# A change to a kernel

A Trainium2 kernel in raw Bass. Each change is traced through the code before it is run; then its result is given, and at the end why.

## The inputs

From the reference program:

~~~python
kernel_name = 'mk_hybrid_d1_jaxref_r4_d22c1f'
~~~

The reference program's inputs, by name, type and shape:

~~~text
L0_attn_a_x: float32 [4, 2048, 256]
L0_attn_a_W_q: float32 [256, 256]
L0_attn_a_W_k: float32 [256, 256]
L0_attn_a_W_v: float32 [256, 256]
L0_attn_a_W_o: float32 [256, 256]
L0_attn_a_b_o: float32 [256]
L0_attn_b_time_decay: float32 [256]
L0_attn_b_time_mix_k: float32 [256]
L0_attn_b_time_mix_v: float32 [256]
L0_attn_b_time_mix_r: float32 [256]
L0_attn_b_Wk: float32 [256, 256]
L0_attn_b_Wv: float32 [256, 256]
L0_attn_b_Wr: float32 [256, 256]
L0_attn_b_Wo: float32 [256, 256]
L0_ffn_W_exp: float32 [256, 1024]
L0_ffn_b_exp: float32 [1024]
L0_ffn_up_weights: float32 [10, 512, 2, 2]
L0_ffn_up_bias: float32 [1024]
L0_ffn_down_weights: float32 [10, 512, 2, 2]
L0_ffn_W_con: float32 [1024, 256]
L0_ffn_b_con: float32 [256]
L0_ffn_down_bias: float32 [256]
~~~

## The kernel

This version passes the check below. Parts that the changes do not touch are left out, as marked.

~~~python
from contextlib import ExitStack
import concourse.bass as bass
from concourse import mybir
F32 = mybir.dt.float32
BF16 = mybir.dt.bfloat16
F32R = mybir.dt.float32r
ALU = mybir.AluOpType
ACT = mybir.ActivationFunctionType
AX = mybir.AxisListType
P = 128
BATCH, SEQ, D = 4, 2048, 256
HEADS, HD = 16, 16
HID = 1024
STAGES = 10
CT = D // P
HT = HID // P
BLK = 512
TT = BLK // P
BPS = SEQ // BLK
NBLK = BATCH * BPS
EPS = 1e-5
GH = 4
HG = HEADS // GH
UNITS = BATCH * HG
KB = SEQ // P
GROUPS = SEQ // BLK
SCALE = float(HD) ** -0.5
NEG = -1e30
LOWEST = -3e38
Q_PART = [0, 0, 1]
K_PART = [0, 1, 0]
PROD = HD * len(Q_PART)
ROWS = PROD + 2
HALF = P // 2
HALVES = ((0, 0), (0, 1), (1, 0))
# ... lines 36 to 42 stand in the diff
    PIECE_AT = 2
    def __init__(self):
        self.tiles = []
        self.plan = {}
        self.round_of_tile = []
        self.first = {}
        self.masked_before = []
        rounds = 0
        masked = 0
        for g in range(GROUPS):
            self.first[g] = len(self.tiles)
            for kb in range(4 * g + 1):
                kind = "full" if kb < 4 * g else "diag"
                for p in range(2):
                    self.tiles.append((kind, g, p, kb))
                    self.round_of_tile.append(rounds + 1)
                    masked += kind == "diag"
                last = len(self.tiles) - 1
                late = 2 + (kind == "diag") + (kb == 0)
                self.add("pv", last + late, (g, kind, kb, last - 1, rounds, masked))
                rounds += 1
            for p in range(2):
                self.tiles.append(("wedge", g, p, 4 * g + 1))
                self.round_of_tile.append(rounds + 1)
                masked += 1
            last = len(self.tiles) - 1
            self.add("pv", last + 3, (g, "wedge", 4 * g + 1, last - 1, rounds, masked))
            rounds += 1
            self.tiles.append(("corner", g, 0, 4 * g + 2))
            self.round_of_tile.append(rounds + 1)
            masked += 1
# ... lines 74 to 82 stand in the diff
        self.peaks = []
        for g in range(GROUPS):
            for p in range(2):
                for qb in range(TT):
                    for j in range(g):
                        self.peaks.append(("full", g, p, qb, j))
            for p in range(2):
                self.peaks.append(("whole", g, p, 3, g))
            for p in range(2):
                self.peaks.append(("mixed", g, p, 0, g))
# ... lines 93 to 101 stand in the diff
        self.add("values", 3 - self.n, ())
        self.banks = 2 * self.n
        self.lap = -(-2 * self.banks // self.RING) * self.RING
    def add(self, kind, step, what):
        self.plan.setdefault(kind, []).append((step, what))
    def due(self, kind, step, u, before=True, after=True):
        for rel in (-1, 0, 1):
            if (rel < 0 and not before) or (rel > 0 and not after):
                continue
            for s, what in self.plan[kind]:
                if s == step - rel * self.n:
                    yield (u + rel, rel) + what
    def peak_due(self, step, u, after=True):
        j = step + self.LEAD
        if j < self.n:
            yield u, 0, j
        elif after:
            yield u + 1, 1, j - self.n
    def place(self, z, s, par):
        return (self.banks * z + 2 * s + par) % self.RING
    def freed(self, u, z, s, par):
        i = self.banks * z + 2 * s + par
        at = i - self.RING + 1
        if i < self.RING:
            back = self.lap + i - self.RING
            while back >= 2 * self.banks:
                back -= self.RING
            at = back + 1 - 2 * self.banks
        return self.banks * (u - z) + at
ST = Steps()
def wait(eng, sem, value):
    if isinstance(value, int) and value <= 0:
        return
    eng.wait_ge(sem, value)
def apart(eng):
    eng.nop(nofuse=True)
class Shared:
    pass
LOW = 7
HIGH = STAGES - LOW
def consts_phase(nc, k, w):
    with ExitStack() as ctx:
        sb = lambda n, s, d=F32: ctx.enter_context(nc.sbuf_tensor(n, s, d))
        ps = lambda n, s, d=F32: ctx.enter_context(nc.psum_tensor(n, s, d))
        sem = lambda n: ctx.enter_context(nc.semaphore(n))
        row = sb("butterfly_row", [1, 2, 2 * HID])
        up_w = sb("up_stage", [P, 2, 2 * HID])
        down_w = sb("down_stage", [P, LOW, 2 * HID])
        high_w = sb("high_weights", [P, 2, HIGH, HT // 2, 4])
# ... lines 151 to 162 left out
        rows = sb("bias_rows", [1, 3, D])
        up_matrix = sb("up_matrix", [P, CT, HID])
        down_matrix = sb("down_matrix", [P, HT, D])
        bank = ps("c_bank", [P, 8, 512])
# ... lines 167 to 203 left out
        def _(sp):
            for n in range(LOW):
                if n >= 2:
                    sp.wait_ge(spread, n - 1)
                sp.dma_start(row[:, n % 2], w.up_weights[n].rearrange("(o k) r c -> o (k r c)", o=1))\
                    .then_inc(row_loaded[n % 2], 16)
            for i, m in enumerate((w.b_o, w.b_con, w.down_bias)):
                sp.dma_start(rows[:, i], m.rearrange("(o n) -> o n", o=1)).then_inc(rows_loaded, 16)
# ... lines 212 to 226 left out
        def _(pool):
            pool.memset(k.ident[:], 0.0).then_inc(ident_step, 1)
            pool.wait_ge(ident_step, 1)
            pool.affine_select(out=k.ident[:], in_=k.ident[:], compare_op=ALU.not_equal, fill=1.0, base=0,
                               pattern=[[-1, P]], channel_multiplier=1).then_inc(ident_step, 1)
            for n in range(LOW):
# ... lines 233 to 235 left out
                pool.partition_broadcast(up_w[:, n % 2], row[:, n % 2]).then_inc(spread, 1)
            pool.wait_ge(ident_step, 2)
            pool.tensor_copy(k.ident_b[:], k.ident[:]).then_inc(made, 1)
            pool.memset(k.minus_half[:], -0.5).then_inc(made, 1)
            pool.wait_ge(rows_loaded, 3 * 16)
            pool.tensor_tensor(rows[:, 1], rows[:, 1], rows[:, 2], ALU.add).then_inc(rows_added, 1)
            pool.wait_ge(rows_added, 1)
            pool.partition_broadcast(k.row_bias[:, 0, :], rows[:, 0]).then_inc(made, 1)
            pool.partition_broadcast(k.row_bias[:, 1, :], rows[:, 1]).then_inc(made, 1)
            pool.wait_ge(made, 4)
        @block.vector
        def _(dve):
            count = [0]
            def high_stages(which, x, stages, base):
                for m, stage in enumerate(stages):
                    src, dst = x[m % 2], x[(m + 1) % 2]
                    for n in range(PAIRS):
                        a, b = pair(stage, n)
                        for r, out in enumerate((a, b)):
                            rc = 2 * r + 1 if which == 0 else 2 + r
                            wide = D + 1 if which == 0 else D
                            dve.wait_ge(high_scaled, base + (m * PAIRS + n) * 2 + r + 1)
                            dve.scalar_tensor_tensor(
                                dst[:, out, 0:wide], src[:, b, 0:wide],
                                high_w[:, which, stage - LOW, n, rc:rc + 1], scaled[:, 2 * n + r, 0:wide],
                                ALU.mult, ALU.add).then_inc(high_done, 1)
                    dve.wait_ge(high_done, base + (m + 1) * PAIRS * 2)
            def low_stages(which, out):
# ... lines 264 to 267 left out
                for m in range(LOW):
# ... lines 269 to 281 left out
                    shape = [P, 2, HID // 2 // s, s]
                    for c in range(2):
                        part = weights[:, :, c] if which == 0 else weights[:, c]
                        half = v[:, c].unsqueeze(1).broadcast_to(shape)
                        dve.tensor_tensor(product[:, c].rearrange("p (r b s) -> p r b s", r=2, s=s), part, half,
# ... lines 287 to 289 left out
                    dve.tensor_tensor(o, product[:, 0].rearrange("p (r b s) -> p r b s", r=2, s=s),
                                      product[:, 1].rearrange("p (r b s) -> p r b s", r=2, s=s),
                                      ALU.add).then_inc(low_stage, 1)
# ... lines 293 to 299 left out
            dve.tensor_tensor(k.hidden_bias[:], up_x[HIGH % 2][:, :, D], up_bias[:], ALU.add).then_inc(bias_ready, 1)
            dve.wait_ge(bias_ready, 1)
        @block.scalar
        def _(act):
# ... lines 304 to 329 left out
            for t in range(2):
                act.wait_ge(turned, t + 1)
                act.activation(exp_cols[:, 4 * t:4 * t + 4, 0:D],
                               bank[:, 2 * t:2 * t + 2, :].rearrange("p b (t n) -> p (b t) n", n=D),
                               ACT.Copy).then_inc(exp_copied, 1)
            for i, dst in enumerate((k.w_r, wo_t)):
                act.wait_ge(turned, 3)
                act.activation(dst[:], bank[:, 4 + i].rearrange("p (a n) -> p a n", a=CT), ACT.Copy)\
                    .then_inc(square_copied, 1)
            act.wait_ge(composed, 1)
            act.activation(k.w_vo[:], bank[:, 6].rearrange("p (a n) -> p a n", a=CT), ACT.Copy).then_inc(vo_copied, 1)
# ... lines 341 to 344 left out
            for t in range(HT):
                act.wait_ge(applied, t + 1)
                act.activation(up_x[0][:, t], bank[:, t, 0:D + 1], ACT.Copy).then_inc(up_copied, 1)
# ... lines 348 to 358 left out
            for t in range(4):
                act.wait_ge(down_applied, t + 1)
                act.activation(down_matrix[:, 2 * t:2 * t + 2], bank[:, t].rearrange("p (t n) -> p t n", n=D),
                               ACT.Copy).then_inc(down_copied, 1)
            for c in range(CT):
                act.wait_ge(up_turned, c + 1)
                act.activation(up_matrix[:, c], bank[:, 4 + 2 * c:6 + 2 * c].rearrange("p b n -> p (b n)"),
# ... lines 366 to 369 left out
        def _(pe):
            pe.wait_ge(ident_step, 2)
            pe.wait_ge(exp_loaded, 2 * 16)
            for t in range(HT):
                for c in range(CT):
                    ins = pe.transpose(bank[:, t // 2, (t % 2) * D + c * P:(t % 2) * D + (c + 1) * P],
# ... lines 376 to 379 left out
            for i in range(2):
                for a in range(CT):
                    for b in range(CT):
                        ins = pe.transpose(bank[:, 4 + i, b * D + a * P:b * D + (a + 1) * P],
# ... lines 384 to 386 left out
            for h in range(CT):
                for m in range(CT):
                    ins = pe.matmul(bank[:, 6, h * D:(h + 1) * D], square[:, 2, m, h * P:(h + 1) * P],
# ... lines 390 to 394 left out
            for t in range(HT):
                pe.matmul(bank[:, t, 0:D + 1], low_up[:, t * P:(t + 1) * P], exp_cols[:, t], start=True, stop=True)\
# ... lines 397 to 400 left out
            for t in range(HT):
                ins = pe.matmul(bank[:, t // 2, (t % 2) * D:(t % 2 + 1) * D], low_down[:, t * P:(t + 1) * P],
# ... lines 403 to 406 left out
            for c in range(CT):
                for t in range(HT):
                    ins = pe.transpose(bank[:, 4 + 2 * c + t // 4, (t % 4) * P:(t % 4 + 1) * P],
                                       up_x[HIGH % 2][:, t, c * P:(c + 1) * P], k.ident[:])
                ins.then_inc(up_turned, 1)
def project_phase(nc, k, w):
    with ExitStack() as ctx:
        sb = lambda n, s, d=F32: ctx.enter_context(nc.sbuf_tensor(n, s, d))
# ... lines 415 to 494 left out
        def _(pool):
            def inverse_std(b, j):
# ... lines 497 to 500 left out
                pool.tensor_scalar(var_eps[:, z], mean_var[:, z, :, 1], EPS, None, ALU.add).then_inc(eps_added, 1)
# ... lines 502 to 567 left out
        def _(act):
# ... lines 569 to 575 left out
            def body(b, j):
# ... lines 577 to 586 left out
                for g in range(HG):
                    act.activation(
                        k.v_all[:, b * HG + g, TT * j:TT * j + TT, :] if isinstance(b, int) else
                        k.v_all[:, bass.ds(b * HG + g, 1), TT * j:TT * j + TT, :].rearrange("p u t d -> p (u t) d"),
                        p_v[:, :, g * GH * HD:(g + 1) * GH * HD], ACT.Copy).then_inc(v_copied, 1)
            act.wait_ge(w_loaded, 3 * 16)
            for c in range(CT):
                act.activation(w_half[0][:, c], w_raw[:, c], ACT.Copy).then_inc(w_high, 1)
            turn(0, 0)
            sequences(act, body)
        @block.tensor
        def _(pe):
            def turn(b, j):
                t = b * BPS + j
                z = j % 2
                wait(pe, xn_done, TT * (t + 1))
                wait(pe, xt_low, CT * t)
                for c in range(CT):
                    for a in range(TT):
                        ins = pe.transpose(p_turn[:, c, a * P:(a + 1) * P], xn[:, z, a, c * P:(c + 1) * P],
                                           k.ident[:])
                ins.then_inc(turned, 1)
            def body(b, j):
                t = b * BPS + j
                z = j % 2
                if not is_last(b, j):
                    turn(b, j + 1) if j + 1 < BPS else turn(b + 1, 0)
                wait(pe, xt_low, CT * (t + 1))
                for m in range(2 * CT):
                    wait(pe, part2, 4 * (t - 1) + m + 1) if not (isinstance(t, int) and t < 1) else None
                    for c in range(CT):
                        for l, r in HALVES:
                            ins = pe.matmul(p_qk[:, m], w_half[l][:, c, m * P:(m + 1) * P], xt[r][:, z, c],
                                            start=(c == 0 and l + r == 0), stop=(c == CT - 1 and l == 1))
                    ins.then_inc(qk_done, 1)
                wait(pe, v_copied, HG * t)
                for a in range(TT):
                    for c in range(CT):
                        for l, r in HALVES:
                            ins = pe.matmul(p_v[:, a], xt[l][:, z, c, a * P:(a + 1) * P], w_half[r][:, c, 2 * D:],
                                            start=(c == 0 and l + r == 0), stop=(c == CT - 1 and l == 1))
                ins.then_inc(v_done, 1)
            turn(0, 0)
            pe.wait_ge(w_low, CT)
            sequences(pe, body)
def attention_phase(nc, k):
    with ExitStack() as ctx:
        sb = lambda n, s, d=F32: ctx.enter_context(nc.sbuf_tensor(n, s, d))
        ps = lambda n, s, d=F32: ctx.enter_context(nc.psum_tensor(n, s, d))
        sem = lambda n: ctx.enter_context(nc.semaphore(n))
        q_op = [sb(f"q_op{z}", [P, 2, SEQ], F32R) for z in range(2)]
# ... lines 638 to 651 stand in the diff
        p_s = ps("p_score", [P, ST.RING, BLK])
        p_m = ps("p_peak", [P, 4, BLK])
        p_o = ps("p_out", [P, BLK])
        loaded = [sem(f"b_loaded{z}") for z in range(2)]
        ones_made = sem("b_ones_made")
        ones_set = sem("b_ones_set")
        values_ready = sem("b_values_ready")
        score_ready = sem("b_score_ready")
        prob_ready = sem("b_prob_ready")
        prob_masked = sem("b_prob_masked")
        round_done = sem("b_round_done")
        peak_ready = sem("b_peak_ready")
        peak_taken = sem("b_peak_taken")
        max_ready = sem("b_max_ready")
        split_step = sem("b_split_step")
        turn_done = sem("b_turn_done")
        shift_sent = [sem(f"b_shift_sent{i}") for i in range(2)]
        o_copied = sem("b_o_copied")
        ctx_stored = [sem(f"b_ctx_stored{i}") for i in range(2)]
        sums_spread = [sem(f"b_sums_spread{i}") for i in range(2)]
        inv_ready = sem("b_inv_ready")
# ... lines 673 to 679 stand in the diff
            for z in range(2):
                for s in range(N):
                    step(z, z, s, z > 0, True)
            with eng.Fori(1, UNITS // 2 - 1) as i:
                for z in range(2):
                    for s in range(N):
                        step(2 * i + z, z, s, True, True)
# ... lines 687 to 693 stand in the diff
        @block.sync
        def _(sp):
            def load(u, z, i):
                dst, src, p = [(t, s, parts) for t, s, parts in ((q_op, k.q_parts, Q_PART), (k_op, k.k_parts, K_PART))][i % 2]
                i, par = i // 4, i // 2 % 2
                sp.dma_start(dst[z][par * HALF + i * HD:par * HALF + (i + 1) * HD, :, :].bitcast(F32),
                             src[u // 2, p[i], z * HALF:(z + 1) * HALF]
                             .rearrange("(p a r) s -> a r p s", p=2, a=2)[par]).then_inc(loaded[z], 16)
            for i in range(ST.PIECES):
                load(0, 0, i)
            sp.wait_ge(ones_made, 1)
            for z in range(2):
                for par in range(2):
                    sp.dma_start(k_op[z][par * HALF + PROD:par * HALF + ROWS].rearrange("r p (n s) -> r (p n) s", s=BLK)
                                 .bitcast(F32),
                                 ones[:].unsqueeze(1).broadcast_to([2, 2 * SEQ // BLK, BLK])).then_inc(ones_set, 16)
            def step(u, z, s, before, after):
                for v, rel, i in ST.due("load", s, u, False, after):
                    wait(sp, score_ready, 2 * N * (v - 1) + 2 * s + 1)
                    apart(sp)
                    if i == 0:
                        wait(sp, peak_ready, N * (v - 1))
                        apart(sp)
                    load(v, (z + rel) % 2, i)
                for v, rel, g in ST.due("shift_send", s, u, before, after):
                    y = (z + rel) % 2
                    wait(sp, turn_done, G * v + g + 1)
                    apart(sp)
                    for par in range(2):
# ... lines 723 to 733 stand in the diff
                    sp.dma_start(k.ctx[v, g], o_t[:, g % 2]).then_inc(ctx_stored[g % 2], 16)
                    wait(sp, inv_ready, G * v + g - 1)
                    apart(sp)
                    sp.dma_start(sums[:, g % 2], o_t[HD::2 * HD, g % 2]).then_inc(sums_spread[g % 2], 16)
                for v, rel, g in ST.due("inv_store", s, u, before, after):
                    wait(sp, inv_ready, G * v + g + 1)
                    apart(sp)
                    sp.dma_start(k.inv[v, g], inv_sums[:, g % 2]).then_inc(inv_stored[g % 2], 16)
            units(sp, step)
            for i in range(2):
                sp.wait_ge(ctx_stored[i], 16 * G // 2 * UNITS)
                sp.wait_ge(inv_stored[i], 16 * G // 2 * UNITS)
        @block.gpsimd
        def _(pool):
# ... lines 748 to 756 stand in the diff
                wait(pool, round_done, ST.rounds * (v - 1))
                apart(pool)
                src = k.v_all[:, v] if isinstance(v, int) else \
                    k.v_all[:, bass.ds(v, 1)].rearrange("p u t d -> p (u t) d")
                pool.tensor_copy(v_op[z][:, :, :, 0:HD], src.rearrange("p t (h d) -> p t h d", h=GH))\
                    .then_inc(values_ready, 1)
            values(0, 0)
            def mask(i, kind):
                slot = prob[:, i % ST.PBUF].rearrange("p b n -> p (b n)").rearrange("p (x w) -> p x w", w=P)
                for part in {"diag": (slot[:, 0::4],), "wedge": (slot[:, 0:4:3], slot[:, 4:8:3]),
                             "corner": (slot[:, 0::2],)}[kind]:
                    ins = pool.affine_select(out=part, in_=part, compare_op=ALU.is_ge, fill=0.0, base=0,
                                             pattern=[[0, part.shape[1]], [1, P]], channel_multiplier=-1)
                return ins
            def step(u, z, s, before, after):
                for v, rel in ST.due("values", s, u, False, after):
                    values(v, (z + rel) % 2)
                if 0 <= s < N and ST.tiles[s][0] != "full":
                    wait(pool, prob_ready, 2 * (N * u + s + 1))
                    apart(pool)
                    mask(s + N * z, ST.tiles[s][0]).then_inc(prob_masked, 1)
                for v, rel, g, _ in ST.due("shift_max", s, u, before, after):
                    c = (G * v + g) * 6
                    wait(pool, max_ready, G * v + g + 1)
                    wait(pool, turn_done, G * v + g)
                    apart(pool)
                    pool.tensor_scalar(big[:], neg_max[:], 4097.0, None, ALU.mult).then_inc(split_step, 1)
                    wait(pool, split_step, c + 1)
                    pool.tensor_tensor(big_rest[:], big[:], neg_max[:], ALU.subtract).then_inc(split_step, 1)
                    wait(pool, split_step, c + 2)
                    apart(pool)
                    high = shift_cols[:, :, :, 0].rearrange("q e p (a c) -> q e p c a", c=2)
                    low = shift_cols[:, :, :, 1].rearrange("q e p (a c) -> q e p c a", c=2)
                    for e in range(2):
                        head = lambda t: t[:, e::2].rearrange("q p (c a) -> q p c a", a=2)
                        pool.tensor_tensor(high[:, e], head(big), head(big_rest), ALU.subtract).then_inc(split_step, 1)
                        wait(pool, split_step, c + 3 + 2 * e)
                        pool.tensor_tensor(low[:, e], head(neg_max), high[:, e], ALU.subtract).then_inc(split_step, 1)
            units(pool, step)
        @block.vector
        def _(dve):
            def peak(v, j):
                kind, g, p, qb, key = ST.peaks[j]
                wait(dve, peak_ready, N * v + j + 1)
                tile = p_m[:, j % 2 * 2:j % 2 * 2 + 2, :]
                first = WINDOW[qb] * SLOTS
                if kind in ("full", "whole"):
                    at = first + (0 if kind == "whole" else key if qb == 0 else 3 + key)
                    dve.tensor_reduce(part_max[:, g, 2 * p:2 * p + 2, at], tile, AX.X, ALU.max)\
                        .then_inc(peak_taken, 1)
                elif kind == "mixed":
                    dve.tensor_reduce(part_max[:, g, 2 * p:2 * p + 2, SLOTS - 1:SLOTS + 3],
                                      tile.rearrange("p b (x w) -> p b x w", w=P), AX.X, ALU.max)\
                        .then_inc(peak_taken, 1)
                else:
                    dve.tensor_reduce(part_max[:, g, :, first:first + 2].rearrange("q (p a) x -> q a p x", p=2),
                                      tile.rearrange("q b (p x w) -> q b p x w", p=2, w=P), AX.X, ALU.max)\
                        .then_inc(peak_taken, 1)
            def step(u, z, s, before, after):
                for v, _, j in ST.peak_due(s, u, after):
                    peak(v, j)
                for v, rel, g, done in ST.due("shift_max", s, u, before, after):
                    wait(dve, peak_taken, N * v + done)
                    wait(dve, split_step, 6 * (G * v + g))
                    dve.tensor_reduce(neg_max[:], part_max[:, g].rearrange("p h (w x) -> p h w x", x=SLOTS),
                                      AX.X, ALU.max, negate=True).then_inc(max_ready, 1)
                for v, rel, g in ST.due("shift_turn", s, u, before, after):
                    wait(dve, split_step, 6 * (G * v + g + 1))
# ... lines 825 to 831 stand in the diff
                    dve.reciprocal(inv_sums[:, g % 2], sums[:, g % 2]).then_inc(inv_ready, 1)
            dve.wait_ge(ones_made, 2)
            units(dve, step)
        @block.scalar
        def _(act):
            def step(u, z, s, before, after):
                if 0 <= s < N:
                    i = s + N * z
                    for par in range(2):
                        wait(act, score_ready, 2 * (N * u + s) + par + 1)
                        if par == 0 and not (isinstance(u, int) and u == 0 and s < ST.PBUF):
                            if s >= ST.PBUF:
                                wait(act, round_done, ST.rounds * u + ST.round_of_tile[s - ST.PBUF])
                            else:
                                wait(act, round_done, ST.rounds * (u - 1) + ST.round_of_tile[s - ST.PBUF + N])
                        act.activation(prob[:, i % ST.PBUF, par, :], p_s[:, ST.place(z, s, par)], ACT.Exp, scale=SCALE)\
                            .then_inc(prob_ready, 1)
                for v, rel, g, rounds in ST.due("o_copy", s, u, before, after):
                    wait(act, round_done, ST.rounds * v + rounds)
                    wait(act, ctx_stored[g % 2], 16 * ((G // 2) * v + g // 2))
                    wait(act, sums_spread[g % 2], 16 * ((G // 2) * v + g // 2))
                    act.activation(o_t[:, g % 2], p_o[:], ACT.Copy).then_inc(o_copied, 1)
# ... lines 854 to 860 stand in the diff
                if ST.first[g] == s and par == 0:
                    y = g % 2
                    wait(pe, shift_sent[y], 16 * SENDS * ((G // 2) * u + g // 2 + 1))
                wait(pe, prob_ready, ST.freed(u, z, s, par))
                out = p_s[:, ST.place(z, s, par)]
                def product(at, p, kb, q0, n):
                    return pe.matmul(out[:, at:at + n], k_op[z][half(par, ROWS), p, kb * P:(kb + 1) * P],
                                     q_op[z][half(par, ROWS), p, q0:q0 + n], start=True, stop=True)
                q0 = g * BLK
                if kind in ("full", "diag"):
                    last = product(0, p, kb, q0, BLK)
                elif kind == "wedge":
                    product(0, p, kb, q0 + P, 3 * P)
                    last = product(3 * P, p, kb + 2, q0 + 3 * P, P)
                else:
                    product(0, 0, kb, q0 + 2 * P, 2 * P)
                    last = product(2 * P, 1, kb, q0 + 2 * P, 2 * P)
                last.then_inc(score_ready, 1)
            def peak_mask(v, y, j):
                kind, g, p, qb, key = ST.peaks[j]
# ... lines 881 to 897 stand in the diff
                def product(at, p, qb, key, n, start):
                    q0 = g * BLK + qb * P
                    return pe.matmul(bank[:, at:at + n], q_op[y][half(par, PROD), p, q0:q0 + P],
                                     k_op[y][half(par, PROD), p, key:key + n], start=start, stop=True,
                                     skip_group_check=True)
                if kind == "full":
                    last = product(0, p, qb, key * BLK, BLK, True)
                elif kind == "whole":
                    last = product(0, p, qb, key * BLK, BLK, False)
                elif kind == "mixed":
                    product(0, p, 0, key * BLK, P, False)
                    last = product(P, p, 2, key * BLK, 3 * P, False)
                else:
                    product(0, 0, 1, key * BLK, 2 * P, False)
                    last = product(2 * P, 1, 1, key * BLK, 2 * P, False)
                return last
            def values_product(v, y, g, kind, kb, first, rounds, masked):
                if kb == 0:
                    wait(pe, o_copied, G * v + g)
                    if g == 0:
                        wait(pe, values_ready, v + 1)
                def product(h, kb, q0, slot, at, n, start, stop):
                    return pe.matmul(p_o[32 * h:32 * h + 2 * HD, q0:q0 + n], v_op[y][:, kb, h, :],
                                     prob[:, slot, h % 2, at:at + n], start=start, stop=stop,
                                     tile_position=(0, 32 * h), skip_group_check=True)
                slot = [(first + N * y + p) % ST.PBUF for p in range(2)]
                if kind == "full":
                    wait(pe, prob_ready, 2 * (N * v + first + 2))
                else:
                    wait(pe, prob_masked, ST.masked * v + masked)
                for h in range(GH):
                    if kind in ("full", "diag"):
                        last = product(h, kb, 0, slot[h // 2], 0, BLK, kb == 0, False)
                    elif kind == "wedge":
                        last = product(h, kb, P, slot[h // 2], 0, 3 * P, False, False)
                    else:
                        last = product(h, kb, 2 * P, slot[0], h // 2 * 2 * P, 2 * P, False, True)
                if kind == "wedge":
                    for h in range(GH):
                        last = product(h, kb + 2, 3 * P, slot[h // 2], 3 * P, P, False, False)
                last.then_inc(round_done, 1)
            def step(u, z, s, before, after):
                peaks = [(v, (z + rel) % 2, j) for v, rel, j in ST.peak_due(s, u, after)]
                for v, y, j in peaks:
                    peak_mask(v, y, j)
                if 0 <= s < N:
# ... lines 944 to 955 stand in the diff
    norms = (1,) if first else (0, 1)
    RAW = 4
    with ExitStack() as ctx:
        sb = lambda n, s, d=F32: ctx.enter_context(nc.sbuf_tensor(f"{name}_{n}", s, d))
        ps = lambda n, s, d=F32: ctx.enter_context(nc.psum_tensor(f"{name}_{n}", s, d))
        sem = lambda n: ctx.enter_context(nc.semaphore(f"{name}_{n}"))
        x_in = sb("x_in", [P, 2 if first else 1, TT, D])
        if not first:
            side = sb("side", [P, 2, TT, D])
        a_t = sb("a_t", [P, CT, BLK], F32R if first else F32)
        if first:
            num = sb("num", [P, 2, CT, BLK])
            inv = sb("inv", [P, CT, BLK])
            a_low = sb("a_low", [P, CT, BLK], F32R)
            wo_half = [sb(f"wo_half{i}", [P, CT, D], F32R) for i in range(2)]
        else:
            state = sb("state", [P, CT, 1 + BLK])
            diff = sb("diff", [P, CT, BLK])
            gate = diff[:].rearrange("p c n -> p (c n)").rearrange("p (a n) -> p a n", a=TT)
            v_in = sb("v_in", [P, CT, BLK])
            r_in = sb("r_in", [P, CT, BLK])
        x_mid = sb("x_mid", [P, 2, TT, D])
        x_bias = sb("x_bias", [P, 2, TT, D])
        xn = sb("xn", [P, TT, D])
        x_t = [sb(f"x_t{i}", [P, CT, BLK], F32R) for i in range(2)]
        hidden = [sb(f"hidden{i}", [P, HT, BLK], F32R) for i in range(2)]
        gelu = sb("gelu", [P, RAW, BLK])
        stats = sb("stats", [P, 2, TT, 6])
        mean_var = sb("mean_var", [P, 2, TT, 2])
        var_eps = sb("var_eps", [P, 2, TT])
        rstd = sb("rstd", [P, 2, TT])
        p_turn = ps("turn", [P, CT, BLK])
        p_h = ps("h", [P, 2, BLK])
        p_y = ps("y", [P, TT, D])
        p_w = ps("w", [P, TT, D])
        p_wide = p_w[:].rearrange("p a n -> p (a n)").rearrange("p (c n) -> p c n", c=CT)
        p_layer = p_w if first else p_turn[:].rearrange("p c n -> p (c n)").rearrange("p (a n) -> p a n", a=TT)
        if not first:
            turn_a = sem("turn_a")
        copied_a = sem("copied_a")
        turn_b = sem("turn_b")
        copied_b = sem("copied_b")
        h_ready = sem("h_ready")
        low_b = sem("low_b")
        gelu_done = sem("gelu_done")
        h_high = sem("h_high")
        h_low = sem("h_low")
        w_ready = sem("w_ready")
# ... lines 1004 to 1023 left out
        else:
# ... lines 1025 to 1030 left out
            mixed = sem("mixed")
# ... lines 1032 to 1064 left out
        def _(sp):
            def load(b, j):
# ... lines 1067 to 1078 left out
                for g in range(HG):
                    rows = slice((g % 2) * HALF, (g % 2 + 1) * HALF)
                    sp.dma_start(num[rows, z, g // 2], k.ctx[b * HG + g, j].rearrange("(h v r) s -> v h r s", h=GH, v=2)[0])\
                        .then_inc(side_loaded[z], 16)
                    sp.dma_start(inv[rows, g // 2],
                                 k.inv[b * HG + g, j].rearrange("(h x) y -> h (x y)", h=GH).unsqueeze(1)
                                 .broadcast_to([GH, HD, BLK])).then_inc(side_loaded[z], 16)
# ... lines 1086 to 1098 left out
        def _(pool):
            def inverse_std(i, t):
                wait(pool, stats_done[i], TT * (t + 1))
                apart(pool)
                pool.tensor_scalar(var_eps[:, i], mean_var[:, i, :, 1], EPS, None, ALU.add).then_inc(eps_added[i], 1)
# ... lines 1104 to 1111 left out
            def body(b, j):
# ... lines 1113 to 1115 left out
                if first:
# ... lines 1117 to 1119 left out
                    for a in range(TT):
                        ins = pool.tensor_tensor(x_in[:, z, a], x_in[:, z, a], k.row_bias[:, 0], ALU.add)
                    ins.then_inc(biased, 1)
                elif after:
# ... lines 1124 to 1126 left out
                for a in range(TT):
                    ins = pool.tensor_tensor(x_bias[:, z, a], x_mid[:, z, a], k.row_bias[:, 1], ALU.add)
# ... lines 1129 to 1135 left out
        def _(dve):
# ... lines 1137 to 1152 left out
            def decay_sum(b, j, step):
                t = b * BPS + j
                if step == 0:
# ... lines 1156 to 1161 left out
                    for c in range(CT):
                        dve.tensor_tensor_scan(state[:, c, 1:BLK + 1],
                                               k.channel[:, 4, c:c + 1].broadcast_to([P, BLK]), a_t[:, c],
                                               state[:, c, 0:1], ALU.mult, ALU.add).then_inc(summed, 1)
                elif step == 1:
# ... lines 1167 to 1170 left out
                else:
# ... lines 1172 to 1174 left out
                    for c in range(CT):
                        ins = dve.scalar_tensor_tensor(out[:, c], diff[:, c], k.channel[:, m, c:c + 1],
                                                       state[:, c, 0:BLK], ALU.mult, ALU.add)
                    ins.then_inc(mixed, 1)
# ... lines 1179 to 1199 left out
            def front(b, j):
# ... lines 1201 to 1204 left out
                if first:
                    wait(dve, biased, t + 1)
                    for a in range(2):
                        ins = dve.tensor_tensor(x_mid[:, z, 2 * a:2 * a + 2], p_w[:, 2 * a:2 * a + 2],
                                                x_in[:, z, 2 * a:2 * a + 2], ALU.add)
                    ins.then_inc(w_read, 1)
                else:
# ... lines 1212 to 1217 left out
                    ins = dve.tensor_tensor(x_mid[:, z], gate, resident(t), ALU.add)
# ... lines 1219 to 1233 left out
            def back(b, j):
# ... lines 1235 to 1241 left out
                for a in range(2):
                    ins = dve.tensor_tensor(out[:, 2 * a:2 * a + 2], p_y[:, 2 * a:2 * a + 2],
                                            x_bias[:, z, 2 * a:2 * a + 2], ALU.add)
# ... lines 1245 to 1278 left out
        def _(act):
# ... lines 1280 to 1297 left out
            def gate_of(b, j):
                if not first:
                    t = b * BPS + j
                    wait(act, r_ready, t + 1)
                    wait(act, mixed, 2 * t + 2)
# ... lines 1303 to 1338 left out
        def _(pe):
# ... lines 1340 to 1364 left out
            def gate_product(b, j):
                if not first:
                    t = b * BPS + j
                    wait(pe, copied_a, t + 1)
                    wait(pe, mixed, 2 * t + 1)
                    rows_product(p_w, r_in, k.w_r).then_inc(r_ready, 1)
            def layer_product(b, j):
# ... lines 1372 to 1384 left out
                else:
                    wait(pe, low_b, CT * t)
                    wait(pe, mixed, 2 * t + 2)
# ... lines 1388 to 1430 left out
def hybrid_block(nc, w):
    k = Shared()
    k.q_parts = nc.dram_tensor("q_parts", (UNITS // 2, 2, P, SEQ), F32, kind="Internal").ap()
    k.k_parts = nc.dram_tensor("k_parts", (UNITS // 2, 2, P, SEQ), F32, kind="Internal").ap()
    k.ctx = nc.dram_tensor("ctx", (UNITS, GROUPS, P, BLK), F32, kind="Internal").ap()
    k.inv = nc.dram_tensor("inv", (UNITS, GROUPS, P, GH * BLK // P), F32, kind="Internal").ap()
    k.up_dram = nc.dram_tensor("up_matrix_dram", (P, CT, HID), F32, kind="Internal").ap()
    k.down_dram = nc.dram_tensor("down_matrix_dram", (P, HT, D), F32, kind="Internal").ap()
    with ExitStack() as ctx:
        sb = lambda n, s, d=F32: ctx.enter_context(nc.sbuf_tensor(n, s, d))
        k.ident = sb("ident", [P, P])
        k.ident_b = sb("ident_b", [P, P], BF16)
# ... lines 1443 to 1451 left out
        with nc.sbuf_tensor("v_all", [P, UNITS, KB, GH * HD], F32) as v_all:
# ... lines 1453 to 1469 left out
def kernel(**inputs):
# ... lines 1471 to 1477 left out
    for name, short in _INS.items():
        a = _np.ascontiguousarray(inputs[name])
        arrays[f"in_{name}"] = a
        args[short] = nc.dram_tensor(f"in_{name}", a.shape, _mybir.dt.from_np(a.dtype), kind="ExternalInput").ap()
    out = nc.dram_tensor("out_0", (BATCH, SEQ, D), _mybir.dt.float32, kind="ExternalOutput").ap()
# ... lines 1483 to 1485 left out
~~~

## The check

Each version is built for the chip and then run in the instruction-level simulator with its race detector on. The run must end, and the outputs must be finite and agree with the reference within bounds. A version can fail by a data race, a semaphore race, a deadlock, NaN or inf, wrong values, a read of memory that it has not written, or a refusal by the build. The simulator fills memory that was never written with NaN and refuses most reads of bytes that still belong to an earlier tile. The race detector takes semaphore waits and drains, with what follows from them, as order. Queue order serves between TensorE's matmuls and transposes, except in the row-tile case below; on another engine it does not order a compute instruction's write after an earlier compute instruction's read, whatever the distance. It also counts as data races, when nothing orders them, two engines on one PSUM bank and 32-partition quadrant, reads included; two matmuls from different row tiles of one tiling mode into one bank and quadrant; and two Pool instructions in which different Q7 cores both read or both write the same 16 partitions, the cores being counted from each operand's start partition. A wait on an engine's compute instruction covers its earlier compute instructions. Most reads of SBUF or PSUM bytes last written under another tensor's name are refused, padding included.

## Change 1, to the kernel above

~~~diff
--- before.py
+++ after.py
@@ -36,7 +36,7 @@
 WINDOW = {0: 0, 2: 1, 1: 2, 3: 3}
 SLOTS = 8
 class Steps:
-    LEAD = 38
+    LEAD = 46
     RING = 3
     PBUF = 8
     PIECES = 12
@@ -74,9 +74,9 @@
             c = len(self.tiles) - 1
             self.add("pv", c + 3, (g, "corner", 4 * g + 2, c, rounds, masked))
             rounds += 1
-            self.add("o_copy", c + 3, (g, rounds))
-            self.add("ctx_store", c + 3, (g,))
-            self.add("inv_store", c + 7, (g,))
+            self.add("o_copy", c + 4, (g, rounds))
+            self.add("ctx_store", c + 5, (g,))
+            self.add("inv_store", c + 16, (g,))
         self.n = len(self.tiles)
         self.rounds = rounds
         self.masked = masked
@@ -93,9 +93,9 @@
             self.peaks.append(("halves", g, 0, 1, g))
             s = len(self.peaks) - 1 - self.LEAD
             self.add("shift_max", s + 1, (g, len(self.peaks)))
-            self.add("shift_turn", s + 3, (g,))
-            self.add("shift_send", s + 3, (g,))
-            assert s + 7 < self.first[g]
+            self.add("shift_turn", s + 4, (g,))
+            self.add("shift_send", s + 4, (g,))
+            assert s + 16 <= self.first[g]
         assert len(self.peaks) == self.n and self.n % 4 == 0
         for i in range(self.PIECES):
             self.add("load", self.PIECE_AT * (i + 1) - self.n, (i,))
@@ -638,14 +638,15 @@
         k_op = [sb(f"k_op{z}", [P, 2, SEQ], F32R) for z in range(2)]
         v_op = [sb(f"v_op{z}", [P, KB, GH, 2 * HD]) for z in range(2)]
         prob = sb("prob", [P, ST.PBUF, 2, BLK])
-        above = sb("above", [P, 2, P], BF16)
+        above = sb("above", [P, 2, 2, P], BF16)
+        pick = sb("pick", [P, 2, P], BF16)
         ones = sb("ones", [2, BLK])
         part_max = sb("part_max", [P, GROUPS, GH, TT * SLOTS])
         neg_max = sb("neg_max", [P, GH, TT])
         big = sb("big", [P, GH, TT])
         big_rest = sb("big_rest", [P, GH, TT])
         shift_cols = sb("shift_cols", [P, 2, 2, 2, TT])
-        shift_turned = sb("shift_turned", [P, 32])
+        shift_turned = sb("shift_turned", [32, 4, 32])
         o_t = sb("o_t", [P, 2, BLK])
         sums = sb("sums", [P, 2, GH * BLK // P])
         inv_sums = sb("inv_sums", [P, 2, GH * BLK // P])
@@ -673,7 +674,7 @@
         inv_stored = [sem(f"b_inv_stored{i}") for i in range(2)]
         block = ctx.enter_context(nc.Block())
         N, G = ST.n, GROUPS
-        SENDS = GH * 4
+        SENDS = GH
         def units(eng, step):
             for s in range(-ST.LEAD, 0):
                 step(0, 0, s, False, False)
@@ -687,7 +688,7 @@
             for z in range(2):
                 for s in range(N):
                     step(UNITS - 2 + z, z, s, True, z == 0)
-            for s in range(N, N + 8):
+            for s in range(N, N + 17):
                 step(UNITS - 1, 1, s, False, False)
         def half(par, n):
             return slice(par * HALF, par * HALF + n)
@@ -723,11 +724,10 @@
                         rows = slice(par * HALF + PROD, par * HALF + ROWS)
                         for p in range(2):
                             at = (2 * par + p) * 8
-                            for b in range(4):
-                                sp.dma_start(q_op[y][rows, p, g * BLK:(g + 1) * BLK]
-                                             .rearrange("r (a b q) -> r b a q", a=TT, b=4)[:, b].bitcast(F32),
-                                             shift_turned[32 * b + at:32 * b + at + 8, :])\
-                                    .then_inc(shift_sent[g % 2], 16)
+                            sp.dma_start(q_op[y][rows, p, g * BLK:(g + 1) * BLK]
+                                         .rearrange("r (a q) -> r a q", a=TT).bitcast(F32),
+                                         shift_turned[at:at + 8].rearrange("c b q -> c (b q)"))\
+                                .then_inc(shift_sent[g % 2], 16)
                 for v, rel, g in ST.due("ctx_store", s, u, before, after):
                     wait(sp, o_copied, G * v + g + 1)
                     apart(sp)
@@ -748,9 +748,18 @@
             pool.memset(ones[:], 1.0).then_inc(ones_made, 1)
             pool.memset(part_max[:], LOWEST).then_inc(ones_made, 1)
             pool.memset(above[:], 0.0).then_inc(ones_made, 1)
-            pool.wait_ge(ones_made, 3)
-            pool.affine_select(out=above[:], in_=above[:], compare_op=ALU.is_ge, fill=NEG, base=0,
-                               pattern=[[0, 2], [-1, P]], channel_multiplier=1).then_inc(ones_made, 1)
+            pool.memset(pick[:], 0.0).then_inc(ones_made, 1)
+            pool.wait_ge(ones_made, 4)
+            for par in range(2):
+                for r in range(2):
+                    row = r * HALF - par * HALF
+                    pool.affine_select(out=above[half(par, HALF), r], in_=above[half(par, HALF), r],
+                                       compare_op=ALU.is_ge, fill=NEG, base=row + par * HALF,
+                                       pattern=[[0, 2], [-1, P]], channel_multiplier=1).then_inc(ones_made, 1)
+                    pool.affine_select(out=pick[half(par, HALF), r], in_=pick[half(par, HALF), r],
+                                       compare_op=ALU.not_equal, fill=1.0, base=row + par * HALF,
+                                       pattern=[[-1, P]], channel_multiplier=1).then_inc(ones_made, 1)
+            pool.wait_ge(ones_made, 12)
             for z in range(2):
                 pool.memset(v_op[z][:, :, :, HD:2 * HD], 1.0).then_inc(ones_made, 1)
             def values(v, z):
@@ -825,7 +834,10 @@
                     if not (isinstance(v, int) and (v, g) == (0, 0)):
                         y = (g - 1) % 2
                         wait(dve, shift_sent[y], 16 * SENDS * ((G // 2) * v + (g + 1 if y == 0 else g) // 2))
-                    dve.transpose(shift_turned[:], shift_cols[:].rearrange("q e p r a -> q (e p r a)")).then_inc(turn_done, 1)
+                    for b in range(4):
+                        last = dve.transpose(shift_turned[:, b], shift_cols[32 * b:32 * b + 32]
+                                             .rearrange("q e p r a -> q (e p r a)"))
+                    last.then_inc(turn_done, 1)
                 for v, rel, g in ST.due("inv_store", s, u, before, after):
                     wait(dve, sums_spread[g % 2], 16 * ((G // 2) * v + g // 2 + 1))
                     wait(dve, inv_stored[g % 2], 16 * ((G // 2) * v + g // 2))
@@ -854,7 +866,7 @@
             units(act, step)
         @block.tensor
         def _(pe):
-            pe.wait_ge(ones_made, 6)
+            pe.wait_ge(ones_made, 14)
             pe.wait_ge(ones_set, 16 * 4)
             def score_bank(u, z, s, par):
                 kind, g, p, kb = ST.tiles[s]
@@ -881,17 +893,14 @@
                 if j == 0:
                     wait(pe, loaded[y], 16 * ST.PIECES * (v // 2 + 1))
                 wait(pe, peak_taken, N * v + j - 1)
-                for par in range(2):
-                    bank = p_m[:, j % 2 * 2 + par]
-                    if kind == "whole":
-                        pe.matmul(bank[:, 3 * P:], k.ident_b[:], above[:, 0], start=True, stop=False,
-                                  skip_group_check=True)
-                    elif kind == "mixed":
-                        pe.matmul(bank.rearrange("p (x w) -> p x w", w=P)[:, 0:4:3], k.ident_b[:], above[:],
-                                  start=True, stop=False, skip_group_check=True)
-                    elif kind == "halves":
-                        pe.matmul(bank.rearrange("p (x w) -> p x w", w=P)[:, 1:4:2], k.ident_b[:], above[:],
-                                  start=True, stop=False, skip_group_check=True)
+                if kind == "full":
+                    return
+                for r in range(2):
+                    for par in range(2):
+                        bank = p_m[:, j % 2 * 2 + par].rearrange("p (x w) -> p x w", w=P)
+                        x = {"whole": bank[:, 3:], "mixed": bank[:, 0:4:3], "halves": bank[:, 1:4:2]}[kind]
+                        pe.matmul(x, pick[half(par, HALF), r], above[half(par, HALF), r, 0:x.shape[1]],
+                                  start=r == 0, stop=False, skip_group_check=True)
             def peak_bank(v, y, j, par):
                 kind, g, p, qb, key = ST.peaks[j]
                 bank = p_m[:, j % 2 * 2 + par]
@@ -944,12 +953,12 @@
                     score_bank(u, z, s, 0)
                 for v, y, j in peaks:
                     peak_bank(v, y, j, 1)
-                for v, rel, *what in ST.due("pv", s, u, before, after):
-                    values_product(v, (z + rel) % 2, *what)
                 if 0 <= s < N:
                     score_bank(u, z, s, 1)
                 for v, y, j in peaks:
                     peak_bank(v, y, j, 0).then_inc(peak_ready, 1)
+                for v, rel, *what in ST.due("pv", s, u, before, after):
+                    values_product(v, (z + rel) % 2, *what)
             units(pe, step)
 def block_pass(nc, k, w, first):
     name = "d" if first else "e"
~~~

### Trace

1. Hunks in order.
 - `LEAD` 38→46: moves every peak step.
 - `o_copy` c+4, `ctx_store` c+5, `inv_store` c+16.
 - `shift_turn` and `shift_send` at s+4; the assert becomes `s + 16 <= first[g]`.
 - `above` becomes [P,2,2,P] BF16; `pick` [P,2,P] BF16 is new; `shift_turned` becomes [32,4,32].
 - `SENDS` 16→4; the tail runs to N+17.
 - `shift_send` becomes one DMA per (par, p).
 - Pool builds `above` and `pick` by halves; `ones_made` ends at 14.
 - DVE does four 32×32 transposes.
 - PE waits `ones_made` for 14.
 - `peak_mask` becomes K=64 products of `pick` and `above`.
 - PE `step` issues pv last.

2. Sizes. Per g the tiles are 2(4g+1)+2+1 = 8g+5, that is 5, 13, 21, 29, so N = 68 and first = 0, 5, 18, 39. Peaks per g are 8g+2+2+1, also 68 in all, ending at 5, 18, 39, 68. With `LEAD = 46`, s = len-1-46 gives -42, -29, -8, 21. The assert asks -26≤0, -13≤5, 8≤18, 37≤39; all hold, so construction goes on.

3. What else depends on `LEAD`? `peak_due` gives unit u+1, peak `j - self.n`, where j = step+46. Peak 0 of the next unit therefore falls at step 68-46 = 22 of unit u. Formerly it fell at step 30. `peak_mask` has `if j == 0: wait(pe, loaded[y], 16 * ST.PIECES * (v // 2 + 1))`, so at step 22 PE needs all twelve pieces of the next unit.

4. When are the pieces issued? `self.add("load", self.PIECE_AT * (i + 1) - self.n, (i,))` with `PIECE_AT = 2` and `PIECES = 12`, neither altered: steps 2, 4, ..., 24 of the preceding unit for i = 0..11. Piece 10 is at step 22 and piece 11 at step 24. Being issued at the same or a later step is not itself a fault, because SP is another queue and may run ahead. The question is what SP waits for.

5. SP runs `wait(sp, score_ready, 2 * N * (v - 1) + 2 * s + 1)` before each load. Take u=0, v=1. Piece 9 at s=20 needs 41, the par 0 bank of score step 20. Piece 10 at s=22 needs 45, the par 0 bank of step 22. Piece 11 at s=24 needs 49, the par 0 bank of step 24. `score_ready` is raised only by PE, in `last.then_inc(score_ready, 1)`, twice per step, so after steps 0..21 it stands at 44.

6. PE's order in step 22 of u=0: `for v, y, j in peaks: peak_mask(v, y, j)` comes first, then `score_bank(u, z, s, 0)`. `peak_due(22, 0, True)` yields (1, 1, 0), since `step(z, z, s, z > 0, True)` passes after=True. So PE waits `loaded[1] >= 16*12*1 = 192`, with v//2 = 0, before the step 22 score. The new `if kind == "full": return` stands after that wait, and peak 0 is of kind "whole" for g=0, so it does not skip it.

7. Can `loaded[1]` reach 192 otherwise? The opening `load(0, 0, i)` loop raises `loaded[0]` only. For z=1 the only source is the `due("load")` loop, with `(z + rel) % 2` = 1. Pieces 0..9 give 160. Piece 10 needs `score_ready` 45, but it stands at 44 and PE is held. PE waits for SP and SP waits for PE. Before the change, step 30 lay after step 24 and the circle did not arise.

8. Does anything stop earlier? The prologue: steps -46..-1 of unit 0 use `loaded[0]`, whose twelve pieces carry no wait. `ones_made`: four memsets, then 2×2×2 = 8 selects make 12, then two `v_op` memsets make 14, which PE's wait matches. `pool.wait_ge(ones_made, 4)` orders the selects after their memsets, and the two par halves write disjoint partitions.

9. The masks: for every par, base is r·64, so `pick` row p' is one at column p'+64r, and `above` is NEG where p'+64r < column. The sum over r gives the full 128-row mask. Par 0 and par 1 are row tiles starting at partitions 0 and 64. The Trainium skill's PSUM page reports a collision when different row tiles write one bank and quadrant; here each par has its own bank, `j % 2 * 2 + par`, so that closes. `start=r == 0` clears once per bank and r=1 adds.

10. The shift path: `shift_cols` columns are (e p r a), 32 of them; transposing block b puts column c at partition c, and `shift_turned[at:at + 8]` read as (b q) gives 128 queries for each r, a. Sends per group are 2×2 = 4 = `SENDS`. DVE waits for the previous `shift_sent` before rewriting, and the last transpose's increment covers the earlier three.

11. pv moved last: it lags its tiles by at most 4 steps against eight `prob` slots, so ACT's `round_done` waits can still be met. The tail: last `inv_store` is at 67+16 = 83 = N+15, inside N+17. Nothing here precedes the stall at step 22 of unit 0.

12. Weighing: the circle of `loaded[1]` and `score_ready` in steps 6 and 7 does not depend on timing, since each wait's only producer sits behind the other wait. No earlier fault or refusal was found in the printed lines. The forecast is that the run stops with PE waiting for 192 and SP waiting for 45.

Verdict before the run: it deadlocks (chance of passing: 3 in 100).

### Result

The version failed with a data race.

~~~text
RaceCondition: Single-core race (core 0)
WRITE(q_op0) without proper synchronization with prior op WRITE(q_op0) that updates b_loaded0 to 176, but this WRITE only waited on b_loaded0 >= 0. Both are SDMA packets (numbered per (queue, engine) ring, over the whole run, in the order their producers registered them): prior is packets on HWDGE queue of SP (qSPDynamicHW) engines 0,1,2,3,4,5,6,7,8,9,10,11,12,13,14,15 (#114 on engine 0); current is packets on HWDGE queue of SP (qSPDynamicHW) engines 0,1,2,3,4,5,6,7,8,9,10,11,12,13,14,15 (#120 on engine 0): same ring (engine 0), but no packet from #114 up to (not including) #120 carries DMB or [cut]
Prior Instruction I-2644 :  SP DMACopy out=[dt.float32@q_op0_set+393216:[[4096, 16], [2048, 2], [1, 2048]]] in=[dt.float32@q_parts_set+294912:[[2048, 16], [65536, 2], [1, 2048]]] queue=qSPDynamicHW mode=Copy oob_is_err=True cce_op=AluOpType.bypass single_packet=False ant_dge_precooked=True  update:S[b_loaded0]+=16
Current Instruction I-2652 :  SP DMACopy out=[dt.float32@q_op0_set+393216:[[4096, 16], [2048, 2], [1, 2048]]] in=[dt.float32@q_parts_set+294912:[[2048, 16], [65536, 2], [1, 2048]]] queue=qSPDynamicHW mode=Copy oob_is_err=True cce_op=AluOpType.bypass single_packet=False ant_dge_precooked=True  update:S[b_loaded0]+=16
~~~

## Why change 1 failed

Another version passed the same check. Against the failing version:

~~~diff
--- before.py
+++ after.py
@@ -40,7 +40,7 @@
     RING = 3
     PBUF = 8
     PIECES = 12
-    PIECE_AT = 2
+    PIECE_AT = 1
     def __init__(self):
         self.tiles = []
         self.plan = {}
~~~

The rule comes from the message: two DMA writes of the same bytes need a wait between them, even on one ring. The Trainium skill's DMA page agrees.

Pieces are planned at `self.PIECE_AT * (i + 1) - self.n`. With `PIECE_AT = 2` and n = 68 that is -66 to -44, pieces 10 and 11 falling at -46 and -44. `units` runs `for s in range(-ST.LEAD, 0)` with u=0. `LEAD = 38` never reached them; `LEAD = 46` does, through rel 0. SP therefore repeats pieces 10 and 11 of unit 0 after the opening `load(0, 0, i)` loop. The wait value `2 * N * (v - 1) + 2 * s + 1` is negative, so `wait` returns at once. Partition 96 (393216/4096) is piece 10, whose first load raises `b_loaded0` to 11·16 = 176.

`PIECE_AT = 1` moves the steps to -67 to -56, outside the prologue. This cures the fault by removing the duplicates.

The duplicate bytes are equal, but the chip is still at risk: fourteen loads now count on `loaded[0]`, so 192 can be reached before every piece has landed, the shared-semaphore hazard on the DMA page. By the code, PE and SP would also stall at step 22 (not run).

The trace in hindsight. Step 8 went wrong: "steps -46..-1 of unit 0 use `loaded[0]`, whose twelve pieces carry no wait". It assumed the opening loop was the only loader of unit 0. Step 4 had listed the load steps as 2 to 24 of the preceding unit, taking only rel 1. Running `due("load", s, 0, False, False)` at s = -46, where rel 0 gives s = -46 = 2·11 - 68, would have shown piece 10 loaded again, and s = -44 piece 11. Twelve loads were in fact fourteen, 224 on `loaded[0]`.

Step 12's "No earlier fault" falls with it. Step 11's "at most 4 steps" is one short: the first diagonal round of g=0 is planned at 1 + 4 = 5, five steps after tile 0, which eight slots still cover. The circle of steps 6 and 7 (192 on `loaded[1]` against 45 on `score_ready`) stands by the code, but comes later and is not run. The passing version lacks it: its pieces are issued at steps 1 to 12, before step 22.

To carry over. When a software pipeline's lead grows, run the prologue's whole range against every plan entry, including those placed for the preceding unit, to see whether work already preloaded is issued again.
